# A change to a kernel

A Trainium2 kernel in raw Bass. Each change is traced through the code before it is run; then its result is given, and at the end why.

## The inputs

From the reference program:

~~~python
kernel_name = 'mk_audio_tower_d1_tok_audfeat512_r4_ddf76b'
~~~

The reference program's inputs, by name, type and shape:

~~~text
x: float32 [128, 750, 64]
L0_tok_w_off: float32 [32, 64, 16]
L0_tok_b_off: float32 [32]
L0_tok_w_def: float32 [128, 64, 16]
L0_tok_b_def: float32 [128]
L0_tok_cls_token: float32 [1, 1, 128]
L0_attn_Wq: float32 [128, 128]
L0_attn_Wk: float32 [128, 128]
L0_attn_Wv: float32 [128, 128]
L0_attn_W1: float32 [16, 256]
L0_attn_b1: float32 [16]
L0_attn_W2: float32 [1, 16]
L0_attn_b2: float32 [1]
L0_ffn_gate_w: float32 [8, 128]
L0_ffn_w1: float32 [8, 128, 128]
L0_ffn_b1: float32 [8, 128]
L0_ffn_w2: float32 [8, 128, 128]
L0_ffn_b2: float32 [8, 128]
L0_ffn_sw1: float32 [128, 128]
L0_ffn_sb1: float32 [128]
L0_ffn_sw2: float32 [128, 128]
L0_ffn_sb2: float32 [128]
~~~

## The kernel

This version passes the check below. Parts that the changes do not touch are left out, as marked.

~~~python
import concourse.bass as bass
from concourse import mybir
from contextlib import ExitStack
B, L, C = 128, 750, 64
K = 16
W = L // K
D = 128
S = W + 1
NB = 8
GB = 6
UNITS = B // NB
LP = 768
WP = LP // K
NG = 4
BP = NB // 2
GP = GB // 2
WG = WP // 16
NBLK = BP * WG
GBLK = GP * WG
XCOLS = 32 * NBLK
GCOLS = 32 * GBLK
TOK = GCOLS + 2 * W
COLS = NB * S
KP = K // 2
CH = LP // 128
HW = W * NG
H = 16
E = 8
RT = 94
RN = COLS // RT
OBLK = -(-COLS // 32)
OLAST = COLS - 32 * (OBLK - 1)
QG = 6
QH = 4 * QG
EPS = 1e-5
ROUND = 8388608.0
TINY = 2.0 ** -126
CONSTS = [
# ... lines 39 to 46 left out
NFIRST = 6
AHEAD = {"m": 0, "e": 0, "r": -1, "f": -2, "g": -2, "d": -2, "c": 1, "b": 1, "n": 1, "h": 2, "k": 1, "a": 3, "p": 3, "q": 3,
         "y": 3, "t": 4, "x": 4}
ORDER = {
# ... lines 51 to 56 left out
ORDERS = {}
def wait(eng, sem, n):
    if isinstance(n, int) and n <= 0:
        return
    eng.wait_ge(sem, n)
class Chain:
    def __init__(self, eng, sem):
        self.eng, self.sem, self.n = eng, sem, 0
    def __call__(self, ins):
        ins.then_inc(self.sem, 1)
        self.n += 1
        self.eng.wait_ge(self.sem, self.n)
def audio_tower(nc, x, consts, rows, pw, est, out):
    fp32, bf16, i32 = mybir.dt.float32, mybir.dt.bfloat16, mybir.dt.int32
    ALU, ACT, AX = mybir.AluOpType, mybir.ActivationFunctionType, mybir.AxisListType
    ctx = ExitStack()
    with ctx:
        def sb(name, shape, dt=fp32):
            return ctx.enter_context(nc.sbuf_tensor(name, shape, dt))
        def sem(name):
            return ctx.enter_context(nc.semaphore(name))
        TH = sb("TH", [128, S, S])
        THf = TH[:, :, :].rearrange("p k q -> p (k q)")
        staged = {"sel": THf[0:72, 0:E * 128], "b2rep": THf[0:72, E * 128:E * 128 + 128]}
        b2r = THf[0:72, E * 128 + 128:E * 128 + 256]
        cs = {name: staged[name] if name in staged else sb("c_" + name, shape) for name, shape in CONSTS}
        ident, center = cs["ident"], cs["center"]
        wof = cs["wof"][:, :].rearrange("p (k o) -> p k o", o=32)
        wdef = cs["wdef"][:, :].rearrange("p (k d) -> p k d", d=D)
        w1e = cs["w1e"][:, :].rearrange("p (e f) -> p e f", f=128)
        w2e = cs["w2e"][:, :].rearrange("p (e f) -> p e f", f=128)
        base = cs["base"][:, :].rearrange("p (t n) -> p t n", n=4)
# ... lines 89 to 96 left out
        w1pad = sb("w1pad", [128, 2, 2, 32])
        w2blk = sb("w2blk", [128, 32])
        pe_b = sb("pe_b", [128, S])
        cls_pe = sb("cls_pe", [128, 1])
        xt = sb("xt", [128, NBLK, 4 * C])
        XT = sb("XT", [128, KP, XCOLS])
# ... lines 103 to 111 left out
        G = [sb(f"G{p}", [128, GBLK * 4, 2 * C]) for p in range(2)]
        VAL = sb("VAL", [128, WG * 4, C])
        VT = sb("VT", [128, KP, GCOLS + 2 * W])
        PXB = [sb(f"PXB{p}", [128, NG * WP * 8]) for p in range(2)]
        WYB = [sb(f"WYB{p}", [128, WP * 8]) for p in range(2)]
        XN = [sb(f"XN{p}", [128, 2, CH * C]) for p in range(2)]
        HT = [sb(f"HT{p}", [128, CH // 2, NG, HW]) for p in range(2)]
        h0 = [sb(f"h0{p}", [128, NB, S]) for p in range(2)]
        SQHC = sb("SQHC", [128, 2 * COLS])
        SQ = [SQHC[:, 0:COLS], sb("SQ1", [128, COLS])[:, :]]
        HC = [SQHC[:, COLS:2 * COLS], sb("HC1", [128, COLS])[:, :]]
        EST = SQHC[:, 0:2 * QG * S].rearrange("p (a n) -> p a n", a=2)
        Z = sb("Z", [128, NB, 64])
        Z2 = [sb(f"Z2{p}", [128, COLS]) for p in range(2)]
        var = sb("var", [RT, RN])
        nt_ = sb("nt_", [RT, RN])
# ... lines 128 to 130 left out
        Y = sb("Y", [128, NB, S])
        V = sb("V", [128, NB // 2, 128])
        hq = sb("hq", [128, S])
        SC = sb("SC", [S, NB, 64])
        smx = sb("smx", [S, NB])
        ssum = sb("ssum", [S, NB])
        sinv = sb("sinv", [S, NB])
        PT = sb("PT", [128, NB // 2, 2 * S])
        h1 = [sb(f"h1{p}", [128, COLS]) for p in range(2)]
        lg = sb("lg", [RT, RN, E])
        eg = sb("eg", [RT, RN, E])
        gmx = sb("gmx", [RT, RN])
        gp = sb("gp", [RT, RN, E])
        gsum = sb("gsum", [RT, RN])
        gall = sb("gall", [RT, RN])
        ginv = sb("ginv", [RT, RN])
        gt = sb("gt", [RT, RN, E, E])
        least = sb("least", [RT, E * E])
        rank = sb("rank", [RT, RN, E])
        cw = sb("cw", [RT, RN, E])
        c3 = sb("c3", [RT, RN, 3, 3, E], bf16)
        cres = sb("cres", [RT, RN, E])
        cT = sb("cT", [72, COLS], bf16)
        HS = sb("HS", [128, 32 * OBLK])
        HE = [sb(f"HE{i}", [128, COLS]) for i in range(4)]
        GE = [sb(f"GE{i}", [128, COLS]) for i in range(4)]
        h2 = HS
        OUTS = [sb(f"OUTS{p}", [128, OBLK, 32]) for p in range(2)]
        bank = [ctx.enter_context(nc.psum_tensor(f"bank{i}", [128, 512], fp32)) for i in range(8)]
        bank3b = bank[3][:, :].bitcast(bf16)
        awp = bank[1][:, 384:384 + GBLK * 8].rearrange("p (k s) -> p k s", s=2)
        HCB, LNB = (6, 5), (7, 5)
        def cols(t):
            return bank[t][:, 0:COLS]
        const_in, zeroed, psum_zeroed, setup_psum, setup_mats, dve_consts = (
            sem(n) for n in ("const_in", "zeroed", "psum_zeroed", "setup_psum", "setup_mats", "dve_consts"))
        blk_in, lneg_in = sem("blk_in"), sem("lneg_in")
        ident_in, first_in = sem("ident_in"), sem("first_in")
        est_full, est_ready, est_out, est_in = sem("est_full"), sem("est_ready"), sem("est_out"), sem("est_in")
        x_in = [sem(f"x_in{j}") for j in range(BP)]
        gathered = [[sem(f"gathered{p}{j}") for j in range(GP)] for p in range(2)]
        xn_in, px_in, wy_in, out_done = ([sem(f"{n}{p}") for p in range(2)] for n in ("xn_in", "px_in", "wy_in", "out_done"))
        pw_out = sem("pw_out")
        x_turned, off_full, off_ready, ot_full, ot_read, idx_ready, pw_ready, rest_ready, e_ready = (
            sem(n) for n in ("x_turned", "off_full", "off_ready", "ot_full", "ot_read", "idx_ready", "pw_ready", "rest_ready", "e_ready"))
        nw_abs, e_abs = sem("nw_abs"), sem("e_abs")
        g_free, vt_ready, tok_full, h0_ready = (sem(n) for n in ("g_free", "vt_ready", "tok_full", "h0_ready"))
        abs_ready, hat_ready, dense_full, dense_read = (
            sem(n) for n in ("abs_ready", "hat_ready", "dense_full", "dense_read"))
        hc_full, sq_ready, hc_ready, var_full, diag_ready, rstd_full, z_ready = (
            [sem(f"{n}{i}") for i in range(2)] for n in ("hc_full", "sq_ready", "hc_ready", "var_full", "diag_ready", "rstd_full", "z_ready"))
        hqk_full, y_full, y_ready, v_full, v_ready, add_ready, th_ready = (
            sem(n) for n in ("hqk_full", "y_full", "y_ready", "v_full", "v_ready", "add_ready", "th_ready"))
        s_full, sc_ready, exp_ready, p_ready, pt_full, pt_ready, av_full, h1_ready = (
            sem(n) for n in ("s_full", "sc_ready", "exp_ready", "p_ready", "pt_full",
                             "pt_ready", "av_full", "h1_ready"))
        gl_full, lg_ready, gexp_ready, c_ready, ct_full, ct_ready = (
            sem(n) for n in ("gl_full", "lg_ready", "gexp_ready", "c_ready", "ct_full", "ct_ready"))
        up_full, he_ready, cb_full, ge_ready, down_done, yacc_full, h2_ready, outs_ready = (
            sem(n) for n in ("up_full", "he_ready", "cb_full", "ge_ready", "down_done", "yacc_full", "h2_ready",
                             "outs_ready"))
        passed = sem("passed")
        dve_chain, act_chain = sem("dve_chain"), sem("act_chain")
        def load_first(eng, parts):
            for bp in parts:
                src = x[bass.ds(2 * bp, 2), :].rearrange("b (t w g n) -> g w b t n", t=WG, w=16, g=NG)
                for g in range(NG):
                    eng.dma_start(xt[32 * g:32 * g + 32, WG * bp:WG * bp + WG, :], src[g]).then_inc(x_in[bp], 16)
        def steps(engine, pieces, first, last):
            for s in range(first, last):
                for name in ORDERS.get(s, ORDER)[engine]:
                    u = s + AHEAD[name[0]]
                    if name in pieces and 0 <= u < UNITS:
                        pieces[name](u // 2, u % 2)
        block = ctx.enter_context(nc.Block())
        @block.sync
        def _(sp):
            def load_x(m, h):
                u = 2 * m + h
                for bp in range(BP):
                    if not (isinstance(m, int) and u == 0):
                        sp.wait_ge(x_turned, 4 * (u - 1) + bp + 1)
                    src = x[bass.ds(NB * u + 2 * bp, 2), :].rearrange(
                        "b (t w g n) -> g w b t n", t=WG, w=16, g=NG)
                    for g in range(NG):
                        sp.dma_start(xt[32 * g:32 * g + 32, WG * bp:WG * bp + WG, :], src[g]).then_inc(x_in[bp], 16)
            def next_x(m, h):
                if not (isinstance(m, int) and 2 * m + h < 1):
                    load_x(m, h)
            def write_positions(m, h):
                u = 2 * m + h
                sp.wait_ge(pw_ready, u + 1)
                for r, t in ((1, px[:, GBLK:NBLK, :]), (0, nw[h][:, GBLK:NBLK, :])):
                    dst = pw[bass.ds(u, 1), r].rearrange("a (g t i n) -> t (a g) i n", g=NG, t=WG, i=32)
                    for wg in range(WG):
                        sp.dma_start(dst[wg], t[:, wg, :]).then_inc(pw_out, 16)
            def spread_positions(m, h):
                u = 2 * m + h
                sp.wait_ge(pw_out, 6 * 16 * (u + 1))
                sp.dma_start(PXB[h][:, :], pw[bass.ds(u, 1), 1].broadcast_to([128, NG * WP * 8])).then_inc(px_in[h], 16)
                wy = pw[bass.ds(u, 1), 0].rearrange("a (g n) -> g a n", g=NG)
                for g in range(NG):
                    sp.dma_start(WYB[h][32 * g:32 * g + 32, :], wy[g].broadcast_to([32, WP * 8])).then_inc(wy_in[h], 16)
            def load_rows(m, h):
                u = 2 * m + h
                if not (isinstance(m, int) and m == 0):
                    sp.wait_ge(dense_read, 2 * (u - 1))
                sp.dma_start(XN[h][:, :, :], x[bass.ds(NB * u + GB, 2), :].rearrange(
                    "b (p n) -> p b n", p=128)).then_inc(xn_in[h], 16)
            def write_estimate(a):
                def piece(m, h):
                    u = 2 * m + h
                    sp.wait_ge(est_ready, 2 * u + a + 1)
                    dst = est[bass.ds(u, 1), a].rearrange("u g p k -> p (u g) k")
                    sp.dma_start(dst, EST[:, a, :].rearrange("p (g k) -> p g k", k=S)).then_inc(est_out, 16)
                return piece
            def read_estimate(m, h):
                u = 2 * m + h
                src = est[bass.ds(u, 1)].rearrange("u a g (j b) k -> (u a g j) (b k)", j=4)
                sp.wait_ge(est_out, 2 * 16 * (u + 1))
                sp.dma_start(SC[:, :, 0:S], src[0:S, 0:COLS].rearrange("q (b k) -> q b k", k=S)).then_inc(est_in, 16)
            def store(m, h):
                u = 2 * m + h
                sp.wait_ge(outs_ready, u + 1)
                dst = out[bass.ds(COLS * u, 32 * (OBLK - 1)), :].rearrange("(k i) (g j) -> g i k j", i=32, g=4)
                end = out[bass.ds(COLS * u + 32 * (OBLK - 1), OLAST), :].rearrange("i (g j) -> g i j", g=4)
                for g in range(4):
                    sp.dma_start(dst[g], OUTS[h][32 * g:32 * g + 32, 0:OBLK - 1, :]).then_inc(out_done[h], 16)
                    sp.dma_start(end[g], OUTS[h][32 * g:32 * g + OLAST, OBLK - 1, :]).then_inc(out_done[h], 16)
            load_first(sp, (0, 1))
            for name, _s in CONSTS[NFIRST:NFIRST + 1]:
                sp.dma_start(cs[name][:, :], consts[name]).then_inc(lneg_in, 16)
            pieces = {"x0": next_x, "p0": write_positions, "q0": spread_positions, "y0": load_rows, "d9": store,
                      "e0": write_estimate(0), "e1": write_estimate(1), "e2": read_estimate}
            steps("sync", pieces, -3, UNITS + 2)
            for h in range(2):
                sp.wait_ge(out_done[h], 8 * 16 * UNITS // 2)
        @block.gpsimd
        def _(pool):
            for name, _s in CONSTS[1:NFIRST]:
                pool.dma_start(cs[name][:, :], consts[name]).then_inc(first_in, 16)
            pool.dma_start(ident[:, :], consts["ident"]).then_inc(ident_in, 16)
            pool.memset(w2blk[:, :], 0.0).then_inc(zeroed, 1)
            pool.memset(w1pad[:, :, :, :], 0.0).then_inc(zeroed, 1)
            pool.memset(PT[:, :, :], 0.0).then_inc(zeroed, 1)
            pool.memset(Z[:, :, :], 0.0).then_inc(zeroed, 1)
            pool.memset(SC[:, :, :], 0.0).then_inc(zeroed, 1)
            pool.memset(HS[:, :], 0.0).then_inc(zeroed, 1)
            pool.memset(spread[:, :], 0.375).then_inc(zeroed, 1)
            pool.memset(mean1[:, :], 1.0 / D).then_inc(zeroed, 1)
            def gathers(m, h):
                u = 2 * m + h
                pool.wait_ge(idx_ready, u + 1)
                for bp in range(GP):
# ... lines 285 to 287 left out
                    for k in range(4 * WG):
                        col = 4 * WG * bp + k
                        pool.indirect_dma_start(
                            out=G[h][:, col, :], out_offset=None, in_=x.rearrange("b (l c) -> (b l) c", c=C),
                            in_offset=bass.IndirectOffsetOnAxis(ap=idx[h][:, col:col + 1], axis=0),
                        ).then_inc(gathered[h][bp], 16)
            for u in range(UNITS):
                gathers(u // 2, u % 2)
        @block.scalar
        def _(act):
            chain = Chain(act, act_chain)
            load_first(act, (2, 3))
            def offsets_out(m, h):
                u = 2 * m + h
                wait(act, ot_full, u)
                act.wait_ge(off_full, u + 1)
                act.activation(off4[:, :], bank[0][:, 0:XCOLS], ACT.Identity, bias=cs["boff"][:, 0:1]).then_inc(off_ready, 1)
            def row_hats(m, h):
                u = 2 * m + h
# ... lines 307 to 311 left out
                act.wait_ge(rest_ready, u + 1)
                act.activation(nw[h][:, :, :], nw[h][:, :, :], ACT.Relu, bias=1.0, scale=-1.0).then_inc(pw_ready, 1)
                for i in range(2):
                    act.activation(e01[h][:, :, :, i], rest[:, :, :], ACT.Abs, bias=float(i)).then_inc(e_abs, 1)
                act.wait_ge(e_abs, 2 * u + 2)
                e = e01[h][:, :, :, :].rearrange("p t n s -> p (t n s)")
                act.activation(e, e, ACT.Relu, bias=1.0, scale=-1.0).then_inc(e_ready, 1)
            def hats(b, half):
                def distances(m, h):
                    u = 2 * m + h
                    if b == 0 and half == 0:
                        act.wait_ge(px_in[h], 16 * (m + 1))
                    wait(act, dense_full, 4 * u + 2 * b + half - 1)
                    for c in range(CH // 2):
                        act.activation(HT[half][:, c, :, :].rearrange("p g (w n) -> p g w n", n=4),
                                       PXB[h][:, :].rearrange("p (g w i n) -> p i g w n", g=NG, i=2, n=4)[:, b, :, 0:W, :],
                                       ACT.Abs, bias=cs["lneg"][:, 3 * half + c:3 * half + c + 1]).then_inc(abs_ready, 1)
                def values(m, h):
                    act.wait_ge(abs_ready, 3 * (4 * (2 * m + h) + 2 * b + half + 1))
                    rows_ = HT[half][:, :, :, :].rearrange("p c g n -> p (c g n)")
                    act.activation(rows_, rows_, ACT.Relu, bias=1.0, scale=-1.0).then_inc(hat_ready, 1)
                return distances, values
            def squares(ln):
                def piece(m, h):
                    act.wait_ge(hc_full[ln], 2 * m + h + 1)
                    act.activation(SQ[ln], cols(HCB[ln]), ACT.Square).then_inc(sq_ready[ln], 1)
                    act.activation(HC[ln], cols(HCB[ln]), ACT.Copy).then_inc(hc_ready[ln], 1)
                return piece
            def value_rows(m, h):
                u = 2 * m + h
                act.wait_ge(v_full, u + 1)
                wait(act, av_full, u)
                act.activation(V[:, :, :], bank[7][:, :].rearrange("p (b n) -> p b n", n=128), ACT.Copy).then_inc(v_ready, 1)
            def hidden_tanh(u, half):
                act.wait_ge(add_ready, 2 * u + half + 1)
                q0, q1 = (0, QH) if half == 0 else (QH, S)
                act.activation(TH[:, q0:q1, :], TH[:, q0:q1, :], ACT.Tanh).then_inc(th_ready, 1)
            def m3(m, h):
                u = 2 * m + h
                act.wait_ge(y_full, u + 1)
                act.activation(Y[:, :, :].rearrange("p b s -> p (b s)"), cols(7), ACT.Copy).then_inc(y_ready, 1)
            def m4(m, h):
                u = 2 * m + h
                hidden_tanh(u, 0)
            def m5(m, h):
                hidden_tanh(2 * m + h, 1)
            def estimates(a):
                def piece(m, h):
                    act.wait_ge(est_full, 2 * (2 * m + h) + a + 1)
                    act.activation(EST[:, a, :], bank[7][:, 0:QG * S], ACT.Copy).then_inc(est_ready, 1)
                return piece
            def m6(m, h):
                act.wait_ge(sc_ready, 2 * m + h + 1)
                for b in range(NB):
                    ins = act.activation(SC[:, b, 0:S], SC[:, b, 0:S], ACT.Exp, bias=smx[:, b:b + 1],
                                         accum_out=ssum[:, b:b + 1])
                ins.then_inc(exp_ready, 1)
            def m7(m, h):
                act.wait_ge(pt_full, 2 * m + h + 1)
                for i in range(2):
                    ins = act.activation(PT[64 * i:64 * i + 64, :, S * i:S * i + S],
                                         bank[5][64 * i:64 * i + 64, 0:NB // 2 * S].rearrange("p (b s) -> p b s", s=S), ACT.Copy)
                ins.then_inc(pt_ready, 1)
            def m12(m, h):
                act.wait_ge(lg_ready, 2 * m + h + 1)
                act.activation(eg[:, :, :], lg[:, :, :], ACT.Exp).then_inc(gexp_ready, 1)
            def gc(m, h):
                u = 2 * m + h
                act.wait_ge(ct_full, u + 1)
                act.activation(cT[:, :], bank3b[0:72, 0:COLS], ACT.Copy).then_inc(ct_ready, 1)
            def shared_hidden(m, h):
                u = 2 * m + h
                act.wait_ge(up_full, 9 * u + 1)
                wait(act, outs_ready, u)
                act.activation(HS[:, 0:COLS], cols(2), ACT.Relu, bias=cs["fb1"][:, E:E + 1]).then_inc(he_ready, 1)
            def hidden(e):
                def piece(m, h):
                    u = 2 * m + h
                    act.wait_ge(up_full, 9 * u + e + 2)
                    wait(act, ge_ready, 8 * u + e - 3)
                    act.activation(HE[e % 4][:, :], cols(2), ACT.Relu, bias=cs["fb1"][:, e:e + 1]).then_inc(he_ready, 1)
                return piece
            act.wait_ge(zeroed, 8)
            act.activation(tables[:, :], mean1[:, :], ACT.Copy)
            act.wait_ge(psum_zeroed, 1)
            act.wait_ge(lneg_in, 16)
            pieces = {"m0": squares(0), "m3": m3, "m41": value_rows, "m4": m4, "m5": m5, "m51": estimates(0), "m52": estimates(1),
                      "r6": m6, "r7": m7, "r9": squares(1), "r12": m12,
                      "gc": gc, "fs": shared_hidden, "a3": offsets_out, "a4": row_hats}
            pieces.update({f"{'hk'[b]}{2 * half + i}": hats(b, half)[i] for b in range(2) for half in range(2) for i in range(2)})
            pieces.update({f"f{e}": hidden(e) for e in range(E)})
            steps("scalar", pieces, -3, -2)
            for name, _s in CONSTS[NFIRST + 1:]:
                act.dma_start(cs[name][:, :], consts[name]).then_inc(const_in, 16)
            act.wait_ge(zeroed, 1)
            for b in range(NB):
                act.dma_start(w2blk[H * b:H * b + H, b:b + 1], rows["w2col"]).then_inc(blk_in, 16)
            steps("scalar", pieces, -2, 0)
            act.wait_ge(psum_zeroed, 8)
            act.wait_ge(setup_psum, 3)
            act.activation(scoreB[:, :], bank[5][:, 0:128], ACT.Copy, scale=float(D) ** -0.5).then_inc(setup_mats, 1)
            act.wait_ge(zeroed, 8)
            for qk in range(2):
                for par in range(2):
                    act.activation(w1pad[:, qk, par, H * par:H * par + H], bank[6 + qk][:, 0:H], ACT.Copy).then_inc(setup_mats, 1)
            steps("scalar", pieces, 0, UNITS + 2)
        @block.vector
        def _(dve):
            chain = Chain(dve, dve_chain)
            for b in range(8):
                dve.memset(bank[b][:, :], 0.0).then_inc(psum_zeroed, 1)
            dve.wait_ge(ident_in, 16)
            dve.wait_ge(first_in, 16 * (NFIRST - 1))
            dve.tensor_copy(identb[:, :], ident[:, :]).then_inc(dve_consts, 1)
            chain(dve.tensor_copy(rowb[:, :], cs["rowbase"][:, :]))
            dve.wait_ge(psum_zeroed, 8)
            def turn_x(bp):
                def piece(m, h):
                    u = 2 * m + h
                    dve.wait_ge(x_in[bp], 16 * NG * (u + 1))
                    if bp == 0:
                        wait(dve, off_full, u)
                    dve.transpose(XT[:, :, 96 * bp:96 * bp + 96].rearrange("p q (t i) -> p t q i", i=32),
                                  xt[:, WG * bp:WG * bp + WG, :].rearrange("p t (q i) -> p t q i", i=32)).then_inc(x_turned, 1)
                return piece
            def stage_a(m, h):
                u = 2 * m + h
                dve.wait_ge(ot_full, u + 1)
                wait(dve, nw_abs, u)
                dve.transpose(offT[:, :, :].rearrange("p t r -> p (t r)"), bank[0][:, 0:XCOLS]).then_inc(ot_read, 1)
                dve.wait_ge(ot_read, u + 1)
                wait(dve, pw_out, 6 * 16 * u)
                chain(dve.tensor_tensor(px[:, :, :], offT[:, :, 4:8], base, ALU.add))
                pxg = px[:, 0:GBLK, :]
                chain(dve.tensor_scalar(rr[:, :, :], pxg, -0.5, 0.0, ALU.add, ALU.max))
                chain(dve.tensor_scalar(rr[:, :, :], rr[:, :, :], float(L - 2), ROUND, ALU.min, ALU.add))
                dve.tensor_tensor(idx[h][:, :].rearrange("p (t n) -> p t n", n=4), rr[:, :, :],
                                  rowb[:, :].unsqueeze(2).broadcast_to([128, GBLK, 4]), ALU.add).then_inc(idx_ready, 1)
                wait(dve, e_abs, 2 * u)
                dve.scalar_tensor_tensor(rest[:, :, :], rr[:, :, :], ROUND, pxg, ALU.subtract, ALU.subtract).then_inc(rest_ready, 1)
                dve.wait_ge(idx_ready, u + 1)
                chain(dve.tensor_scalar(rowb[:, :], rowb[:, :], float(NB * LP), None, ALU.add))
            def rstd(ln):
                def piece(m, h):
                    dve.wait_ge(var_full[ln], 2 * m + h + 1)
                    chain(dve.tensor_scalar(var[:, :], bank[LNB[ln]][0:RT, COLS:COLS + RN], EPS, None, ALU.add))
                    chain(dve.tensor_scalar(ishift[:, :], var[:, :].bitcast(i32), 1, None, ALU.logical_shift_right))
                    chain(dve.tensor_scalar(ry[:, :].bitcast(i32), ishift[:, :], -1.0, float(0x5F1FFFF9), ALU.mult, ALU.add))
                    chain(dve.scalar_tensor_tensor(nt_[:, :], ry[:, :], -0.703952253, ry[:, :], ALU.mult, ALU.mult))
                    chain(dve.tensor_tensor(nt_[:, :], nt_[:, :], var[:, :], ALU.mult))
                    chain(dve.scalar_tensor_tensor(ry[:, :], nt_[:, :], 1.68191391, ry[:, :], ALU.add, ALU.mult))
                    chain(dve.tensor_tensor(nt_[:, :], ry[:, :], ry[:, :], ALU.mult))
                    chain(dve.tensor_tensor(nt_[:, :], nt_[:, :], var[:, :], ALU.mult))
                    chain(dve.scalar_tensor_tensor(nt_[:, :], nt_[:, :], -10.0 / 3.0, nt_[:, :], ALU.add, ALU.mult))
                    chain(dve.scalar_tensor_tensor(ry[:, :], nt_[:, :], 5.0, ry[:, :], ALU.add, ALU.mult))
                    dve.tensor_tensor(diag[ln][:, :, :], ident[0:RT, 0:RT].unsqueeze(1).broadcast_to([RT, RN, RT]),
                                      ry[:, :].unsqueeze(2).broadcast_to([RT, RN, RT]), ALU.mult).then_inc(diag_ready[ln], 1)
                return piece
            def normalize(ln):
                def piece(m, h):
                    dve.wait_ge(rstd_full[ln], 2 * m + h + 1)
                    dve.wait_ge(hc_ready[ln], 2 * m + h + 1)
                    if ln:
                        dve.tensor_tensor(Z2[h][:, :], HC[1], cols(5), ALU.mult).then_inc(z_ready[1], 1)
                    else:
                        dve.tensor_tensor(Z[:, :, 0:S], HC[0].rearrange("p (b s) -> p b s", b=NB),
                                          cols(7).rearrange("p (b s) -> p b s", b=NB), ALU.mult).then_inc(z_ready[0], 1)
                return piece
            def combine(bp):
                def piece(m, h):
                    u = 2 * m + h
                    if bp == 0:
                        dve.wait_ge(e_ready, u + 1)
                        chain(dve.tensor_tensor(awp.rearrange("p (t n) s -> p t n s", n=4), e01[h][:, :, :, :],
                                                nw[h][:, 0:GBLK, :].unsqueeze(3).broadcast_to([128, GBLK, 4, 2]), ALU.mult))
                    dve.wait_ge(gathered[h][bp], 16 * 4 * WG * (m + 1))
                    k0 = 4 * WG * bp
                    n = 4 * WG
                    pairs = G[h][:, k0:k0 + n, :].rearrange("p k (s c) -> p k s c", s=2)
                    chain(dve.tensor_tensor(pairs, pairs, awp[:, k0:k0 + n, :].unsqueeze(3).broadcast_to([128, n, 2, C]), ALU.mult))
                    dve.tensor_tensor(VAL[:, :, :], pairs[:, :, 0, :], pairs[:, :, 1, :], ALU.add).then_inc(g_free, 1)
                    dve.wait_ge(g_free, GP * u + bp + 1)
                    if bp == 0:
                        wait(dve, tok_full, u)
                    dve.transpose(VT[:, :, 96 * bp:96 * bp + 96].rearrange("p q (t i) -> p t q i", i=32),
                                  VAL[:, :, :].rearrange("p (t n) (c i) -> p t (n c) i", t=WG, i=32)).then_inc(vt_ready, 1)
                return piece
            def dense_out(b):
                def piece(m, h):
                    u = 2 * m + h
                    dve.wait_ge(dense_full, 4 * u + 2 * b + 2)
                    dve.wait_ge(wy_in[h], 16 * NG * (m + 1))
                    wait(dve, tok_full, u)
                    dst = VT[:, :, GCOLS + W * b:GCOLS + W * b + W].rearrange("p (n c) w -> p c n w", c=2)
                    got = bank[0][:, 0:2 * HW].rearrange("p (c w n) -> p c n w", c=2, n=4)
                    wy = WYB[h][:, :].rearrange("p (w i n) -> p i n w", i=2, n=4)[:, b, :, 0:W]
                    for c in range(2):
                        ins = dve.tensor_tensor(dst[:, c], got[:, c], wy, ALU.mult)
                    ins.then_inc(dense_read, 1)
                return piece
            def b3(m, h):
                dve.wait_ge(tok_full, 2 * m + h + 1)
                got = bank[0][:, 0:GCOLS].rearrange("p (a w i) -> p a i w", a=GP, i=2)
                dst = h0[h][:, 0:GB, 1:S].rearrange("p (a i) w -> p a i w", i=2)
                for a in range(GP):
                    dve.tensor_tensor(dst[:, a], got[:, a, :, 0:W], pe_b[:, 1:S].unsqueeze(1).broadcast_to([128, 2, W]), ALU.add)
                dve.tensor_tensor(h0[h][:, GB:NB, 1:S], bank[0][:, GCOLS:TOK].rearrange("p (b w) -> p b w", b=2),
                                  pe_b[:, 1:S].unsqueeze(1).broadcast_to([128, 2, W]), ALU.add).then_inc(h0_ready, 1)
            def m3(m, h):
                dve.wait_ge(hqk_full, 2 * m + h + 1)
                chain(dve.tensor_scalar(hq[:, :], bank[6][:, 0:S], cs["b1h"][:, 0:1], None, ALU.add))
                pair_sums(0)
            def pair_sums(half):
                q0, q1 = (0, QH) if half == 0 else (QH, S)
                dve.tensor_tensor(TH[:, q0:q1, :], hq[:, q0:q1].unsqueeze(2).broadcast_to([128, q1 - q0, S]),
                                  bank[6][:, S:2 * S].unsqueeze(1).broadcast_to([128, q1 - q0, S]), ALU.add).then_inc(add_ready, 1)
            def m4(m, h):
                pair_sums(1)
            def m6(m, h):
                dve.wait_ge(s_full, 2 * m + h + 1)
                sc = bank[6][0:S, 0:COLS].rearrange("p (b s) -> p b s", b=NB)
                dve.wait_ge(est_in, 16 * (2 * m + h + 1))
                chain(dve.scalar_tensor_tensor(SC[:, :, 0:S], sc, cs["b2col"][0:S, 0:1], SC[:, :, 0:S], ALU.add, ALU.add))
                dve.tensor_reduce(smx[:, :], SC[:, :, 0:S], AX.X, ALU.max, negate=True).then_inc(sc_ready, 1)
            def m7(m, h):
                dve.wait_ge(exp_ready, 2 * m + h + 1)
                chain(dve.reciprocal(sinv[:, :], ssum[:, :]))
                dve.tensor_tensor(SC[:, :, 0:S], SC[:, :, 0:S], sinv[:, :].unsqueeze(2).broadcast_to([S, NB, S]),
                                  ALU.mult).then_inc(p_ready, 1)
            def m8(m, h):
                dve.wait_ge(av_full, 2 * m + h + 1)
                dve.tensor_tensor(h1[h][:, :], cols(5), h0[h][:, :, :].rearrange("p b s -> p (b s)"), ALU.add).then_inc(h1_ready, 1)
            def m12(m, h):
                u = 2 * m + h
                dve.wait_ge(gl_full, u + 1)
                glv = bank[5][0:RT, 0:RN * E].rearrange("p (t e) -> p t e", e=E)
                chain(dve.reduce_max(gmx[:, :], glv, AX.X))
                dve.tensor_tensor(lg[:, :, :], glv, gmx[:, :].unsqueeze(2).broadcast_to([RT, RN, E]),
                                  ALU.subtract).then_inc(lg_ready, 1)
            def m13(m, h):
                other = lg[:, :, :].unsqueeze(2).broadcast_to([RT, RN, E, E])
                own = lg[:, :, :].unsqueeze(3).broadcast_to([RT, RN, E, E])
                dve.wait_ge(lg_ready, 2 * m + h + 1)
                chain(dve.tensor_tensor(gt[:, :, :, :], other, own, ALU.subtract))
                gtv = gt[:, :, :, :].rearrange("p t i j -> p t (i j)")
                chain(dve.tensor_tensor(gtv, gtv, least[:, :].unsqueeze(1).broadcast_to([RT, RN, E * E]), ALU.is_ge))
                chain(dve.reduce_sum(rank[:, :, :], gt[:, :, :, :], AX.X))
            def m14(m, h):
# ... lines 560 to 565 left out
                chain(dve.tensor_tensor(cw[:, :, :], gp[:, :, :], ginv[:, :].unsqueeze(2).broadcast_to([RT, RN, E]), ALU.mult))
                wait(dve, ct_full, 2 * m + h)
                def thrice(t):
                    return t[:, :, :].unsqueeze(2).broadcast_to([RT, RN, 3, E])
# ... lines 570 to 573 left out
            def weighted(e):
                def piece(m, h):
                    u = 2 * m + h
                    dve.wait_ge(he_ready, 9 * u + e + 2)
                    dve.wait_ge(cb_full, 8 * u + e + 1)
                    wait(dve, down_done, 9 * u + e - (2 if e >= 4 else 3))
                    dve.tensor_tensor(GE[e % 4][:, :], HE[e % 4][:, :], cols(3), ALU.mult).then_inc(ge_ready, 1)
                return piece
            def d8(m, h):
                dve.wait_ge(yacc_full, 2 * m + h + 1)
                dve.scalar_tensor_tensor(h2[:, 0:COLS], cols(4), cs["sb2"][:, 0:1], h1[h][:, :], ALU.add, ALU.add).then_inc(h2_ready, 1)
            def d9(m, h):
                u = 2 * m + h
                dve.wait_ge(h2_ready, u + 1)
                if not (isinstance(m, int) and m == 0):
                    dve.wait_ge(out_done[h], 8 * 16 * m)
                dve.transpose(OUTS[h][:, :, :].rearrange("p k j -> p (k j)"), h2[:, :]).then_inc(outs_ready, 1)
# ... lines 591 to 619 left out
        def _(pe):
            def b3(m, h):
                u = 2 * m + h
                pe.wait_ge(vt_ready, GP * (u + 1))
                pe.wait_ge(dense_read, 2 * (u + 1))
                for q in range(KP):
                    mm = pe.matmul(bank[0][:, 0:TOK], wdef[:, q, :], VT[:, q, :], start=(q == 0), stop=(q == KP - 1))
                mm.then_inc(tok_full, 1)
            def a3(m, h):
                u = 2 * m + h
                if isinstance(m, int) and u < 2:
                    wait(pe, ot_read, u)
                else:
                    pe.wait_ge(h0_ready, u - 1)
# ... lines 634 to 640 left out
            def a4(m, h):
                pe.wait_ge(off_ready, 2 * m + h + 1)
                pe.matmul(bank[0][:, 0:XCOLS], cs["selm"][:, :], off4[:, :], start=True, stop=True).then_inc(ot_full, 1)
            def dense(b, half):
                def piece(m, h):
                    u = 2 * m + h
                    if half == 0:
                        if b == 1:
                            pe.wait_ge(dense_read, 2 * u + 1)
                        elif isinstance(m, int) and u >= UNITS - 1:
                            pe.wait_ge(h0_ready, u)
                        else:
                            pe.wait_ge(ot_read, u + 2)
                        pe.wait_ge(xn_in[h], 16 * (m + 1))
                    pe.wait_ge(hat_ready, 4 * u + 2 * b + half + 1)
                    for c in range(2):
                        for k in range(CH // 2):
                            ch = CH // 2 * half + k
                            for g in range(NG):
                                mm = pe.matmul(bank[0][32 * g:32 * g + 32, HW * c:HW * c + HW],
                                               XN[h][:, b, C * ch + 32 * c:C * ch + 32 * c + 32], HT[half][:, k, g, :],
                                               start=(c == 0 and ch == 0), stop=(ch == CH - 1), skip_group_check=True)
                    mm.then_inc(dense_full, 1)
                return piece
            def centered(ln):
                def piece(m, h):
                    u = 2 * m + h
                    if ln:
                        pe.wait_ge(h1_ready, u + 1)
                        src = h1[h][:, :]
                    else:
                        wait(pe, sc_ready, u)
                        pe.wait_ge(h0_ready, u + 1)
                        src = h0[h][:, :, :].rearrange("p b s -> p (b s)")
                    pe.matmul(cols(HCB[ln]), center[:, :], src, start=True, stop=True).then_inc(hc_full[ln], 1)
                return piece
            def variance(ln):
                def piece(m, h):
                    u = 2 * m + h
                    if ln:
                        pe.wait_ge(hc_ready[1], u + 1)
                    else:
                        wait(pe, est_ready, 2 * u)
                    pe.wait_ge(sq_ready[ln], u + 1)
                    for t in range(RN):
                        mm = pe.matmul(bank[LNB[ln]][0:RT, COLS + t:COLS + t + 1], SQ[ln][:, RT * t:RT * t + RT], mean1[:, :],
                                       start=True, stop=True)
                    mm.then_inc(var_full[ln], 1)
                return piece
            def spread_rstd(ln):
                def piece(m, h):
                    pe.wait_ge(diag_ready[ln], 2 * m + h + 1)
                    pe.matmul(cols(LNB[ln]), spread[0:RT, :], diag[ln][:, :, :].rearrange("p t r -> p (t r)"),
                              start=True, stop=True).then_inc(rstd_full[ln], 1)
                return piece
            def values(m, h):
                pe.wait_ge(y_ready, 2 * m + h + 1)
                for b in range(NB // 2):
                    mm = pe.matmul(bank[7][:, 128 * b:128 * b + 128], Z[:, 2 * b:2 * b + 2, :].rearrange("p b s -> p (b s)"),
                                   cs["wvT"][:, :], start=True, stop=True)
                mm.then_inc(v_full, 1)
            def m3(m, h):
                u = 2 * m + h
                pe.wait_ge(z_ready[0], u + 1)
                for qk in range(2):
                    for par in range(2):
                        for g in range(4):
                            mm = pe.matmul(bank[6][32 * g:32 * g + 32, qk * S:qk * S + S], w1pad[:, qk, par, :],
                                           Z[:, 2 * g + par, 0:S], start=(par == 0), stop=(par == 1), skip_group_check=True)
                mm.then_inc(hqk_full, 1)
                pe.matmul(cols(7), scoreB[:, :], Z[:, :, 0:S], start=True, stop=True).then_inc(y_full, 1)
            def m5(m, h):
                u = 2 * m + h
                pe.wait_ge(add_ready, 2 * u + 2)
                for b in range(NB):
                    mm = pe.matmul(bank[6][0:S, S * b:S * b + S], Y[:, b, :], Z[:, b, 0:S], start=True, stop=True)
                mm.then_inc(s_full, 1)
            def estimate(a):
                def piece(m, h):
                    u = 2 * m + h
                    pe.wait_ge(th_ready, 2 * u + a + 1)
                    if a == 0:
                        pe.wait_ge(v_ready, u + 1)
                    else:
                        pe.wait_ge(est_ready, 2 * u + 1)
                    for j in range(4):
                        q0, q1 = QH * a + j, min(QH * a + QH, S)
                        n = len(range(q0, q1, 4))
                        mm = pe.matmul(bank[7][32 * j:32 * j + 32, 0:n * S], w2blk[:, :], TH[:, q0:q1:4, :],
                                       start=True, stop=True, skip_group_check=True)
                    mm.then_inc(est_full, 1)
                return piece
            def m7(m, h):
                pe.wait_ge(p_ready, 2 * m + h + 1)
                wait(pe, lg_ready, 2 * m + h)
                pe.sem_inc(passed, 1)
                for b in range(NB // 2):
                    mm = pe.transpose(bank[5][:, S * b:S * b + S], SC[:, 2 * b:2 * b + 2, :].rearrange("p b s -> p (b s)"),
                                      ident[0:S, 0:S])
                mm.then_inc(pt_full, 1)
            def m8(m, h):
                pe.wait_ge(pt_ready, 2 * m + h + 1)
                for b in range(NB // 2):
                    mm = pe.matmul(bank[5][:, 2 * S * b:2 * S * b + 2 * S], V[:, b, :], PT[:, b, :], start=True, stop=True)
                mm.then_inc(av_full, 1)
            def m12(m, h):
                u = 2 * m + h
                pe.wait_ge(z_ready[1], u + 1)
                for t in range(RN):
                    mm = pe.matmul(bank[5][0:RT, E * t:E * t + E], Z2[h][:, RT * t:RT * t + RT], cs["gwT"][:, :],
                                   start=True, stop=True)
                mm.then_inc(gl_full, 1)
            def gc(m, h):
                u = 2 * m + h
                pe.wait_ge(c_ready, u + 1)
                wait(pe, ge_ready, 8 * u)
                for t in range(RN):
                    mm = pe.transpose(bank3b[0:72, RT * t:RT * t + RT], c3[:, t, :, :, :].rearrange("p a b e -> p (a b e)"),
                                      identb[0:RT, 0:RT])
                mm.then_inc(ct_full, 1)
            def up(e):
                def piece(m, h):
                    u = 2 * m + h
                    if e == E:
                        wait(pe, he_ready, 9 * u)
                    else:
                        pe.wait_ge(he_ready, 9 * u + e + 1)
                    pe.matmul(cols(2), w1e[:, e, :], Z2[h][:, :], start=True, stop=True).then_inc(up_full, 1)
                return piece
            def spread_weights(e):
                def piece(m, h):
                    u = 2 * m + h
                    if e == 0:
                        pe.wait_ge(ct_ready, u + 1)
                    else:
                        pe.wait_ge(ge_ready, 8 * u + e)
                    pe.matmul(cols(3), selb[:, e, :], cT[:, :], start=True, stop=True).then_inc(cb_full, 1)
                return piece
            def down(e):
                def piece(m, h):
                    u = 2 * m + h
                    if e == E:
                        pe.wait_ge(he_ready, 9 * u + 1)
                        wait(pe, h2_ready, u)
                    else:
                        pe.wait_ge(ge_ready, 8 * u + e + 1)
                    pe.matmul(cols(4), w2e[:, e, :], HS[:, 0:COLS] if e == E else GE[e % 4][:, :],
                              start=(e == E), stop=False).then_inc(down_done, 1)
                return piece
            def d8(m, h):
                pe.matmul(cols(4), b2s[:, :], cT[:, :], start=False, stop=True).then_inc(yacc_full, 1)
            pieces = {"m0": centered(0), "m1": variance(0), "m2": spread_rstd(0), "m3": m3, "m4": values, "m5": m5,
                      "m51": estimate(0), "m52": estimate(1), "r7": m7, "r8": m8, "r9": centered(1), "r10": variance(1),
                      "r11": spread_rstd(1), "r12": m12,
                      "gc": gc, "fs": up(E), "ds": down(E), "d8": d8, "b3": b3, "a3": a3, "a4": a4}
            pieces.update({f"n{2 * b + half}": dense(b, half) for b in range(2) for half in range(2)})
            pieces.update({f"f{e}": up(e) for e in range(E)})
            pieces.update({f"g{e}": spread_weights(e) for e in range(E)})
# ... lines 799 to 803 left out
            steps("tensor", pieces, -3, 0)
            pe.wait_ge(blk_in, 16 * NB)
            pe.wait_ge(const_in, 16 * (len(CONSTS) - NFIRST - 1))
            pe.wait_ge(zeroed, 8)
            pe.wait_ge(psum_zeroed, 8)
            pe.wait_ge(dve_consts, 5)
            pe.matmul(bank[5][:, 0:128], cs["wq"][:, :], cs["wk"][:, :], start=True, stop=True).then_inc(setup_psum, 1)
            pe.matmul(bank[6][:, 0:H], cs["wq"][:, :], cs["w1qT"][:, :], start=True, stop=True).then_inc(setup_psum, 1)
            pe.matmul(bank[7][:, 0:H], cs["wk"][:, :], cs["w1kT"][:, :], start=True, stop=True).then_inc(setup_psum, 1)
            pe.wait_ge(setup_mats, 5)
            steps("tensor", pieces, 0, UNITS + 2)
def kernel(**inputs):
    import numpy as np
    import concourse.bacc as bacc
    from concourse.bass_utils import run_bass_kernel_spmd
    f = np.float32
    a = {n: np.asarray(v) for n, v in inputs.items()}
    p = np.arange(128)
    def taps(w):
        o = w.shape[0]
        return w.reshape(o, 2, 32, NG, 4).transpose(3, 2, 4, 1, 0).reshape(128, KP * o)
# ... lines 825 to 840 left out
            selm[:, r // 4, 4 * gg + r % 4, gg, r] = 1
    sel = np.zeros((3, 3, E, E, 128), f)
    for e in range(E):
        sel[:, 0, e, e] = 1
    xp = np.zeros((B, LP, C), f)
    xp[:, 0:L] = a["x"]
    W1 = a["L0_attn_W1"]
    host = {
        "ident": np.eye(128, dtype=f), "wof": taps(a["L0_tok_w_off"][dydx]), "selm": selm.reshape(128, 128),
        "base": base.reshape(128, NBLK * 4), "boff": boff1, "rowbase": rowbase.astype(f),
        "lneg": -(CH * p[:, None] + np.arange(CH)[None, :]).astype(f), "wdef": taps(a["L0_tok_w_def"]),
        "bdef": a["L0_tok_b_def"][:, None], "cls": a["L0_tok_cls_token"].reshape(128, 1), "peT": pe.T,
        "center": (np.eye(128) - 1.0 / D).astype(f), "wq": a["L0_attn_Wq"], "wk": a["L0_attn_Wk"], "wvT": a["L0_attn_Wv"].T,
        "w1qT": W1[:, :D].T, "w1kT": W1[:, D:].T, "b1h": np.tile(a["L0_attn_b1"], NB)[:, None],
        "gwT": a["L0_ffn_gate_w"].T, "tri": np.broadcast_to(np.tril(np.ones((E, E), f), -1).reshape(1, 64), (128, 64)),
        "w1e": np.concatenate([a["L0_ffn_w1"], a["L0_ffn_sw1"][None]]).transpose(1, 0, 2).reshape(128, 9 * 128),
        "w2e": np.concatenate([a["L0_ffn_w2"], a["L0_ffn_sw2"][None]]).transpose(1, 0, 2).reshape(128, 9 * 128),
        "fb1": np.concatenate([a["L0_ffn_b1"], a["L0_ffn_sb1"][None]]).T, "sel": sel.reshape(72, E * 128),
        "b2col": np.broadcast_to(a["L0_attn_b2"], (128, 1)), "b2rep": np.tile(a["L0_ffn_b2"], (9, 1)),
        "b2mask": np.repeat(np.tile(np.eye(3, dtype=f), (3, 1)), E, 0), "sb2": a["L0_ffn_sb2"][:, None],
        "w2col": a["L0_attn_W2"].T, "x": xp.reshape(B, LP * C),
    }
    nc = bacc.Bacc("TRN2", target_bir_lowering=False, num_devices=1)
    arrays, aps = {}, {}
    for name, v in host.items():
        v = np.ascontiguousarray(v)
        arrays[f"in_{name}"] = v
        aps[name] = nc.dram_tensor(f"in_{name}", v.shape, mybir.dt.from_np(v.dtype), kind="ExternalInput").ap()
    out = nc.dram_tensor("out_0", (B * S, D), mybir.dt.float32, kind="ExternalOutput").ap()
    pw = nc.dram_tensor("pw", (UNITS, 2, NG * WP * 8), mybir.dt.float32, kind="Internal").ap()
    est = nc.dram_tensor("est", (UNITS, 2, QG, 128, S), mybir.dt.float32, kind="Internal").ap()
    audio_tower(nc, aps["x"], aps, aps, pw, est, out)
    r = run_bass_kernel_spmd(nc, [arrays], core_ids=[0])
    return r.results[0]["out_0"].reshape(B, S, D)
~~~

## The check

Each version is built for the chip and then run in the instruction-level simulator with its race detector on. The run must end, and the outputs must be finite and agree with the reference within bounds. A version can fail by a data race, a semaphore race, a deadlock, NaN or inf, wrong values, a read of memory that it has not written, or a refusal by the build. The simulator fills memory that was never written with NaN and refuses most reads of bytes that still belong to an earlier tile.

## Change 1, to the kernel above

~~~diff
--- before.py
+++ after.py
@@ -159,7 +159,7 @@
         bank = [ctx.enter_context(nc.psum_tensor(f"bank{i}", [128, 512], fp32)) for i in range(8)]
         bank3b = bank[3][:, :].bitcast(bf16)
         awp = bank[1][:, 384:384 + GBLK * 8].rearrange("p (k s) -> p k s", s=2)
-        HCB, LNB = (6, 5), (7, 5)
+        HCB, LNB, UPB = (6, 5), (7, 5), (2, 1)
         def cols(t):
             return bank[t][:, 0:COLS]
         const_in, zeroed, psum_zeroed, setup_psum, setup_mats, dve_consts = (
@@ -383,13 +383,13 @@
                 u = 2 * m + h
                 act.wait_ge(up_full, 9 * u + 1)
                 wait(act, outs_ready, u)
-                act.activation(HS[:, 0:COLS], cols(2), ACT.Relu, bias=cs["fb1"][:, E:E + 1]).then_inc(he_ready, 1)
+                act.activation(HS[:, 0:COLS], cols(UPB[9 * u % 2]), ACT.Relu, bias=cs["fb1"][:, E:E + 1]).then_inc(he_ready, 1)
             def hidden(e):
                 def piece(m, h):
                     u = 2 * m + h
                     act.wait_ge(up_full, 9 * u + e + 2)
                     wait(act, ge_ready, 8 * u + e - 3)
-                    act.activation(HE[e % 4][:, :], cols(2), ACT.Relu, bias=cs["fb1"][:, e:e + 1]).then_inc(he_ready, 1)
+                    act.activation(HE[e % 4][:, :], cols(UPB[(9 * u + e + 1) % 2]), ACT.Relu, bias=cs["fb1"][:, e:e + 1]).then_inc(he_ready, 1)
                 return piece
             act.wait_ge(zeroed, 8)
             act.activation(tables[:, :], mean1[:, :], ACT.Copy)
@@ -761,11 +761,9 @@
             def up(e):
                 def piece(m, h):
                     u = 2 * m + h
-                    if e == E:
-                        wait(pe, he_ready, 9 * u)
-                    else:
-                        pe.wait_ge(he_ready, 9 * u + e + 1)
-                    pe.matmul(cols(2), w1e[:, e, :], Z2[h][:, :], start=True, stop=True).then_inc(up_full, 1)
+                    n = 9 * u + (0 if e == E else e + 1)
+                    wait(pe, he_ready, n - 1)
+                    pe.matmul(cols(UPB[n % 2]), w1e[:, e, :], Z2[h][:, :], start=True, stop=True).then_inc(up_full, 1)
                 return piece
             def spread_weights(e):
                 def piece(m, h):
~~~

### Trace

1. The diff, hunk by hunk.
 - Hunk 1 adds `UPB = (2, 1)`: PSUM banks 2 and 1.
 - Hunk 2, `shared_hidden`: ACT reads `cols(UPB[9 * u % 2])` in place of `cols(2)`; touches HS, `up_full`, `he_ready`.
 - Hunk 2, `hidden(e)`: ACT reads `cols(UPB[(9 * u + e + 1) % 2])`; touches HE[e % 4].
 - Hunk 3, `up(e)`: PE writes `cols(UPB[n % 2])` with n = 9u for e == E and 9u+e+1 otherwise. The wait on `he_ready` drops from n to n-1.

2. Sizes. W = 750//16 = 46, S = 47, COLS = 8·47 = 376. A bank holds 512 fp32, so `cols(1)` covers columns 0..375 and the output fits in one bank. WP = 48, WG = 3, GP = 3, GBLK = 9. No SBUF or PSUM allocation changes.

3. Do writer and reader choose the same bank? For u = 0: up(E) has n = 0 and bank 2, and shared_hidden uses 0 % 2, bank 2. up(0) has n = 1 and bank 1, and hidden(0) uses (0+0+1) % 2, bank 1. up(7) has n = 8 and bank 2; hidden(7) also takes 8 % 2. For u = 1: n = 9, bank 1, and `9 * u % 2` parses as (9u) % 2 = 1, bank 1. For u = 15: up(E) has n = 135 and bank 1; up(7) has n = 143 and bank 1, and hidden(7) agrees. The indices match throughout.

4. Is the weaker wait enough for reuse of a bank? Matmul n overwrites what matmul n-2 wrote. The ACT read of matmul k is the (k+1)-th increment of `he_ready`, so the read of n-2 brings it to n-1. `wait(pe, he_ready, n - 1)` is exactly that value. At n = 0 and n = 1 the helper skips, as its `n <= 0` test says, and both banks are then fresh. At n = 9 the wait is 8, which is hidden(6) of unit 0, whose bank was 7 % 2 = bank 1. This closes.

5. Can `up_full` running two ahead satisfy a wait wrongly? ACT waits for 9u+1 or 9u+e+2. PE alone increments, and the Trainium skill's tensor engine page states that MATMULs complete in program order. A larger count still implies the needed matmul is done. No deadlock is added either: the new wait is lower than the old one.

6. What else leaned on the removed wait? Z2[h] is rewritten by `normalize(1)` of unit u+2. DVE had to pass weighted(7) of unit u, which waits `he_ready` ≥ 9u+9, so all nine ups were read before. HE reuse keeps `wait(act, ge_ready, 8 * u + e - 3)`, and HS keeps `outs_ready`. `down(E)` keeps its own `he_ready` wait. Nothing is lost there.

7. Who else uses bank 1? The printed line is `awp = bank[1][:, 384:384 + GBLK * 8]`, columns 384..455. The bytes are disjoint from 0..375, and clearing written-bits does not alter data. Nevertheless it is the same 2 KiB bank on all 128 partitions. DVE writes awp in `combine(0)` and reads it in `combine(0)`, `combine(1)` and `combine(2)` as the second operand of `chain(dve.tensor_tensor(pairs, pairs, awp[...]...))`. The Trainium skill's PSUM page says that two engines on one bank and quadrant at once collide even at disjoint columns, reads against reads included, and that ordering must be by bank.

8. Is `combine` ordered with `up` or with the ACT reads? AHEAD gives "c" = 1 and "f" = -2, so at step s DVE combines unit s+1 while PE and ACT run the FFN of unit s-2. At s = 2 that is combine of unit 3 beside ups of unit 0. The waits of combine are `e_ready`, `gathered`, its own chain, `g_free`, and `tok_full` at bp 0 after the awp write. None concerns `up_full` or `he_ready`. The waits of `up` and `hidden` are `he_ready`, `up_full`, `ge_ready`, `outs_ready`. None concerns `g_free` or `vt_ready`.

9. Could neighbours in program order supply the edge? PE `b3` waits `vt_ready` ≥ 3(u+1), so ups placed after b3 of unit s+1 follow all its combines. On DVE, a combine placed after weighted(e) follows the bank reads up to hidden(e) through `he_ready`. If all combines sit on one side of the eight weighted pieces, with b3 correspondingly placed on PE, the accesses would be ordered.

10. If a combine sits among the weighted pieces, for example after weighted(2) in unit 0, what runs beside it? DVE has released `ge_ready` = 3. ACT hidden(3) needs `ge_ready` ≥ 0 and up(3), with n = 4 in bank 2; up(4) has n = 5 in bank 1 and waits `he_ready` ≥ 4, which is hidden(2), already done. A `g3` piece ahead of it on PE waits only `ge_ready` ≥ 3. So up(4) may write bank 1, and hidden(4), needing `ge_ready` ≥ 1, may read it while DVE reads awp. Before the change bank 2 held the `up` outputs and no DVE piece touched it.

11. The ORDER table and the piece names on the vector engine are in lines left out, so the exact placement is not shown. The existing code does guard banks at disjoint columns: `variance(0)` waits `est_ready` before writing columns 376..379 of bank 7, while EST reads 0..281. `variance(1)` waits `hc_ready[1]` before writing the tail of bank 5. No corresponding wait was added for bank 1.

12. Remaining legality: ACT reading PSUM and PE writing fp32 PSUM are unchanged in form. Bank 1 was zeroed by DVE at the start, before PE's `psum_zeroed` wait of 8.

13. Weighing: indices, counts and reuse hold. The one fault is bank 1 shared between PE/ACT and DVE's awp with no wait between them. Ordering would have to come from the piece order, for example one that keeps combines clear of the whole FFN, which a schedule that overlaps units three apart makes less likely. The forecast is a PSUM bank conflict, reported as a race; values would otherwise agree.

Verdict before the run: it fails with a data race (chance of passing: 27 in 100).

### Result

The version failed with a data race.

~~~text
PsumBankConflict: PSUM bank conflict (core 0): DVE WRITE(bank1) and the earlier PE WRITE(bank1) both use PSUM bank 1, partitions 0-31, and nothing orders them: the earlier instruction is PE instruction #519 and engine DVE is only synchronized with PE instructions through #464.
Prior Instruction I-8137 :  PE Matmult out=[dt.float32@bank1_set:[[512, 128], [1, 376]]] in=[dt.float32@Z20_set:[[376, 128], [1, 376]], dt.float32@c_w1e_set:[[1152, 128], [1, 128]]] start_tensor_calc=True stop_tensor_calc=True tile_size=(128, 128) tile_position=(0, 0)  update:S[up_full]++1
Current Instruction I-4749 : DVE TensorTensor wait:S[e_ready]>=4 out=[dt.float32@bank1_set+384:[[512, 128], [1, 72]]] in=[dt.float32@e011_set:[[72, 128], [1, 72]], dt.float32@nw1_set:[[48, 128], [1, 36], [0, 2]]] op=AluOpType.mult  update:S[dve_chain]++1
~~~

## Trying a fix

Steps 7 and 8 found this fault. PE #519 is an up matmul into bank 1, columns 0 to 375; DVE I-4749, waiting `e_ready` >= 4, writes unit 3's `awp` at column 384. Moving private `awp` to SBUF keeps both up banks without cross-engine waits.

~~~diff
--- before.py
+++ after.py
@@ -159,5 +159,5 @@
         bank = [ctx.enter_context(nc.psum_tensor(f"bank{i}", [128, 512], fp32)) for i in range(8)]
         bank3b = bank[3][:, :].bitcast(bf16)
-        awp = bank[1][:, 384:384 + GBLK * 8].rearrange("p (k s) -> p k s", s=2)
+        awp = sb("awp", [128, GBLK * 4, 2])[:, :, :]
         HCB, LNB, UPB = (6, 5), (7, 5), (2, 1)
         def cols(t):
~~~

Among printed pieces, bank 1 then holds only up outputs, ordered by `he_ready` and `up_full`. DVE alone touches `awp`, and `chain` orders its write and reads; the shape is unchanged. The new cost is 72 fp32, 288 bytes per partition. Printed sizes plus likely sizes for left-out tensors come to about 195 KiB against roughly 208 KiB usable, so it should fit. A left-out use of bank 1 or a larger hidden allocation remains the main risk. Chance of passing: 88 in 100.

The patched version passed the check.

The run confirms that the kernel passes with `awp` in SBUF, and so that the added allocation fits; the version was not run on a chip. The patch cures the fault in the printed lines and keeps the two up banks. It gives up 288 bytes per partition and adds no order. The totals near 195 KiB rested partly on guessed sizes of left-out tensors, and the pass does not confirm the figure itself.

## Why change 1 failed

The deciding rule is the Trainium skill's PSUM page: order two engines by bank and quadrant, not by address. Before the change, the `up` matmuls and their ACT reads used bank 2, so in the printed lines bank 1 held only `awp`, which DVE alone touches. If the accesses coincide on a chip, that page reports PSUM_COLLISION, dropped writes and wrong reads, so the failing version's results there could be wrong (not run).

The trace in hindsight. The forecast was right. Steps 7 and 8 decided it: the shared bank 1, then unit 3's `combine` beside unit 0's ups with no wait between. Step 10's example, `awp` reads beside up(4), is a different pair from the reported one, which is a write against an earlier matmul; step 10 marked it as an example only.

Steps 3, 4 and 6 on the indices, the `he_ready` counts and the reuse of Z2 and HE are borne out as far as a run can: the patched version keeps all of those lines and passes. Step 4's remark that both banks are fresh at n = 0 and n = 1 holds only for the up outputs: when up(0) of unit 0 runs at step 2, DVE has already used bank 1 for `awp` of units 0 to 2, and PE `b3`'s wait on `vt_ready`, not a wait of `up`, covers that use. Steps 9 to 11 leaned on the left-out ORDER table; the failing run settles that doubt, since DVE was synchronised with PE only through #464, short of #519.

To carry over. When a change moves matmul outputs into another PSUM bank, list every user of that bank, including slices under other names such as `awp`, and check that accesses of different engines to the same 32-partition quadrant of it are ordered, directly or through other waits, even where the columns are disjoint. Where they are not, add the order or move one of the users out of the bank.
